# A change to a kernel

A Trainium2 kernel in Tile for eight cores. Each change is traced through the code before it is run; then its result is given, and at the end why.

## The inputs

From the reference program:

~~~python
kernel_name = 'mk_xattn_seq_d2_seqx_r2_5af85a'
~~~

The reference program's inputs, by name, type and shape, before any split over the cores:

~~~text
x: bfloat16 [16, 256, 512]
ctx_1024: bfloat16 [16, 256, 512]
L0_xattn_ln1_g: bfloat16 [512]
L0_xattn_ln1_b: bfloat16 [512]
L0_xattn_ln2_g: bfloat16 [512]
L0_xattn_ln2_b: bfloat16 [512]
L0_xattn_ln3_g: bfloat16 [512]
L0_xattn_ln3_b: bfloat16 [512]
L0_xattn_a1_wq: bfloat16 [512, 512]
L0_xattn_a1_wk: bfloat16 [512, 512]
L0_xattn_a1_wv: bfloat16 [512, 512]
L0_xattn_a1_wo: bfloat16 [512, 512]
L0_xattn_a1_bo: bfloat16 [512]
L0_xattn_a2_wq: bfloat16 [512, 512]
L0_xattn_a2_wk: bfloat16 [512, 512]
L0_xattn_a2_wv: bfloat16 [512, 512]
L0_xattn_a2_wo: bfloat16 [512, 512]
L0_xattn_a2_bo: bfloat16 [512]
L0_xattn_ff_w1: bfloat16 [512, 4096]
L0_xattn_ff_b1: bfloat16 [4096]
L0_xattn_ff_w2: bfloat16 [2048, 512]
L0_xattn_ff_b2: bfloat16 [512]
L0_xattn_d_q1: bfloat16 [1]
L0_xattn_d_k1: bfloat16 [1]
L0_xattn_d_v1: bfloat16 [1]
L0_xattn_d_w1: bfloat16 [1]
L0_xattn_d_q2: bfloat16 [1]
L0_xattn_d_k2: bfloat16 [1]
L0_xattn_d_v2: bfloat16 [1]
L0_xattn_d_w2: bfloat16 [1]
L1_xattn_ln1_w: bfloat16 [512]
L1_xattn_ln1_b: bfloat16 [512]
L1_xattn_ln2_w: bfloat16 [512]
L1_xattn_ln2_b: bfloat16 [512]
L1_xattn_Wq: bfloat16 [512, 512]
L1_xattn_bq: bfloat16 [512]
L1_xattn_Wk: bfloat16 [512, 512]
L1_xattn_bk: bfloat16 [512]
L1_xattn_Wv: bfloat16 [512, 512]
L1_xattn_bv: bfloat16 [512]
~~~

## The kernel

This version passes the check below.

~~~python
import concourse.tile as tile
from concourse import mybir
from concourse.masks import make_identity
from concourse.kernels.custom_comms.mesh import tile_mesh_allgather_device
F32 = mybir.dt.float32
BF = mybir.dt.bfloat16
F16 = mybir.dt.float16
I8 = mybir.dt.int8
I32 = mybir.dt.int32
A = mybir.AluOpType
AF = mybir.ActivationFunctionType
AX = mybir.AxisListType
D = 512
N = 256
NB = 2
SCALE0 = 32 ** -0.5
MAGIC = 1024.0
def input_shard_spec():
    s = ("core_a", "core_b", "hbm")
    return {"x": (s, None, None), "ctx_1024": (s, None, None)}
def kernel(tc, ins, outs):
    nc = tc.nc
    I = {k.replace("L0_xattn_", "a_").replace("L1_xattn_", "l_"): v for k, v in ins.items()}
    out = outs[0]
    with (
        tc.sbuf_pool(name="const", bufs=1) as cp,
        tc.sbuf_pool(name="work", bufs=2) as wp,
        tc.sbuf_pool(name="soft", bufs=3) as sp,
        tc.psum_pool(name="psS", bufs=2) as psS,
        tc.psum_pool(name="psM", bufs=2) as psM,
        tc.psum_pool(name="psA", bufs=1) as psA,
        tc.psum_pool(name="psT", bufs=1) as psT,
    ):
        def load_w(name, ncols=D, rows=D, tag=None):
            k = rows // 128
            t = cp.tile([128, k, ncols], BF, name=name, tag=tag or name)
            nc.sync.dma_start(out=t[:], in_=I[name][:, :].rearrange("(k p) n -> p k n", p=128))
            return t
        def kpn(ap):
            return ap.rearrange("(k p) n -> p k n", p=128)
        def load_T(ap, cols, name, tag=None):
            t = cp.tile([128, D // 128, cols], BF, name=name, tag=tag or name)
            nc.sync.dma_start_transpose(t[:], ap)
            return t
        x0 = [cp.tile([128, 2, D], BF, name=f"x0_{b}") for b in range(NB)]
        def load_x(b):
            nc.sync.dma_start(out=x0[b][:], in_=I["x"][b, :, :].rearrange("(t p) d -> p t d", p=128))
        early = ["a_ln1_g", "a_ln1_b"]
        rows = ["a_ln2_g", "a_ln2_b", "a_ln3_g", "a_ln3_b",
                "l_ln1_w", "l_ln1_b", "l_ln2_w", "l_ln2_b", "l_bq", "l_bk"]
        dn = ["a_d_q1", "a_d_k1", "a_d_v1", "a_d_w1", "a_d_q2", "a_d_k2", "a_d_v2", "a_d_w2"]
        prow0 = cp.tile([8, 128], BF, name="prow0")
        prow = cp.tile([72, 128], BF, name="prow")
        drow = cp.tile([1, 8], BF, name="drow")
        small = []
        for i, nme in enumerate(early):
            small.append((prow0[4 * i:4 * i + 4, :], I[nme][:].rearrange("(c p) -> c p", p=128)))
        for i, nme in enumerate(dn):
            small.append((drow[0:1, i:i + 1], I[nme][None, :]))
        bc = {}
        for nme in ("a_ff_b2", "l_bv"):
            bc[nme] = cp.tile([128, D], BF, name="bc_" + nme)
        for nme in ("a_a1_bo", "a_a2_bo"):
            bc[nme] = cp.tile([1, D], BF, name="br_" + nme)
            small.append((bc[nme][:], I[nme][None, :]))
        for i, nme in enumerate(rows):
            small.append((prow[4 * i:4 * i + 4, :], I[nme][:].rearrange("(c p) -> c p", p=128)))
        small.append((prow[40:72, :], I["a_ff_b1"][:].rearrange("(c p) -> c p", p=128)))
        for nme in ("a_ff_b2", "l_bv"):
            small.append((bc[nme][:], I[nme][None, :].to_broadcast([128, D])))
        small.reverse()
        def load_small(n):
            for _ in range(n):
                dst, src = small.pop()
                nc.sync.dma_start(out=dst, in_=src)
        ident = cp.tile([128, 128], BF, name="ident")
        make_identity(nc, ident[:])
        load_x(0)
        load_small(10)
        warm = psM.tile([128, 4, 128], F32, name="mm")
        for i in range(48):
            nc.tensor.matmul(warm[:, i % 4, :], ident[:], ident[:], start=True, stop=True)
        wq1 = load_w("a_a1_wq")
        load_x(1)
        wk1 = load_w("a_a1_wk")
        load_small(1)
        wv1 = load_w("a_a1_wv")
        load_small(4)
        ctxT = load_T(I["ctx_1024"][:, :, :].rearrange("b n d -> (b n) d"), NB * N, "ctxT")
        load_small(2)
        wk2 = load_w("a_a2_wk")
        load_small(2)
        wv2 = load_w("a_a2_wv")
        load_small(2)
        wo1 = load_w("a_a1_wo")
        load_small(2)
        wq2 = load_w("a_a2_wq")
        load_small(len(small))
        def load_ctx(ctx0, b):
            nc.sync.dma_start(out=ctx0[b][:], in_=I["ctx_1024"][b, :, :].rearrange("(t p) d -> p t d", p=128))
        def load_w1(w1, c, k):
            nc.sync.dma_start(out=w1[k][:, c], in_=I["a_ff_w1"][128 * k:128 * k + 128, c])
        def load_w2(w2, i):
            nc.sync.dma_start(out=w2[i][:], in_=kpn(I["a_ff_w2"][512 * i:512 * i + 512, :]))
        def late_loads(wo2, w1, w2, wkL, wvL, ctx0):
            late = [lambda: load_ctx(ctx0, 0),
                    lambda: nc.sync.dma_start_transpose(wkL[:], I["l_Wk"][:, :]),
                    lambda: nc.sync.dma_start_transpose(wvL[:], I["l_Wv"][:, :]),
                    lambda: load_ctx(ctx0, 1),
                    lambda: nc.sync.dma_start(out=wo2[:], in_=kpn(I["a_a2_wo"][:, :]))]
            for half in range(2):
                for i in (1, 0):
                    c = slice(2048 * i + 1024 * half, 2048 * i + 1024 * half + 1024)
                    for kk in (0, 2):
                        late.append(lambda c=c, kk=kk: (load_w1(w1, c, kk), load_w1(w1, c, kk + 1)))
            for i in range(4):
                late.append(lambda i=i: load_w2(w2, i))
            return late
        ones1 = cp.tile([1, 128], BF, name="ones1")
        nc.vector.memset(ones1[:], 1.0)
        m1024 = cp.tile([128, 1], BF, name="m1024")
        nc.vector.memset(m1024[:], -MAGIC)
        mhalf = cp.tile([128, 2], F32, name="mhalf")
        nc.vector.memset(mhalf[:], -0.5)
        epsc = cp.tile([128, 2], F32, name="epsc")
        nc.vector.memset(epsc[:], 1e-5)
        pc0_ps = psT.tile([128, 8], BF, name="tp")
        nc.tensor.transpose(pc0_ps[:], prow0[:], ident[0:8, 0:8])
        pc0 = cp.tile([128, 8], F32, name="pc0")
        nc.vector.tensor_copy(pc0[:], pc0_ps[:])
        pc = cp.tile([128, 72], F32, name="pc")
        col = {nme: pc0[:, 4 * i:4 * i + 4] for i, nme in enumerate(early)}
        col.update({nme: pc[:, 4 * i:4 * i + 4] for i, nme in enumerate(rows)})
        b1 = pc[:, 40:72]
        def late_params():
            pc_ps = psT.tile([128, 72], BF, name="tp")
            nc.tensor.transpose(pc_ps[:], prow[:], ident[0:72, 0:72])
            nc.vector.tensor_copy(pc[:], pc_ps[:])
        dps = psM.tile([128, 8], F32, name="mm")
        nc.tensor.matmul(dps[:], ones1[:], drow[:], start=True, stop=True)
        dd = cp.tile([128, 8], F32, name="dd")
        nc.vector.tensor_copy(dd[:], dps[:])
        dinv = cp.tile([128, 8], F32, name="dinv")
        nc.vector.reciprocal(dinv[:], dd[:])
        sc = cp.tile([128, 2], F32, name="sc")
        nsc = cp.tile([128, 2], F32, name="nsc")
        dwv = cp.tile([128, 2], F32, name="dwv")
        for i in range(2):
            o = 4 * i
            nc.vector.tensor_scalar(sc[:, i:i + 1], dd[:, o:o + 1], dd[:, o + 1:o + 2], SCALE0, A.mult, A.mult)
            nc.vector.tensor_scalar(nsc[:, i:i + 1], sc[:, i:i + 1], -1.0, None, A.mult)
            nc.vector.tensor_scalar(dwv[:, i:i + 1], dd[:, o + 2:o + 3], dd[:, o + 3:o + 4], None, A.mult)
        fl = cp.tile([128, 8], F32, name="fl")
        for i in range(2):
            nc.vector.tensor_scalar(fl[:, 2 * i:2 * i + 1], sc[:, i:i + 1], nsc[:, i:i + 1], 32.0 * 128 * 128, A.max, A.mult)
            nc.vector.tensor_scalar(fl[:, 2 * i:2 * i + 1], fl[:, 2 * i:2 * i + 1], 60.0, None, A.is_le)
            nc.vector.tensor_scalar(fl[:, 2 * i + 1:2 * i + 2], dd[:, 4 * i + 3:4 * i + 4], 254.5, 1.0, A.mult, A.is_ge)
        nc.vector.tensor_tensor(fl[:, 4:6], fl[:, 0:2], fl[:, 2:4], A.mult)
        fi = cp.tile([128, 1], I32, name="fi")
        nc.vector.tensor_tensor(fi[:], fl[:, 4:5], fl[:, 5:6], A.mult)
        def sreg(name, ap):
            r = nc.scalar.alloc_register(name)
            nc.scalar.reg_load(r, ap.bitcast(I32))
            return r
        rsc = [sreg(f"rsc{i}", sc[0:1, i:i + 1]) for i in range(2)]
        def ln_T(xt, g, bb, name, hT=None, acts=()):
            st = wp.tile([128, 2, 6], F32, name="st")
            mv = wp.tile([128, 2, 2], F32, name="mv")
            rs = wp.tile([128, 2], F32, name="rs")
            for t in range(2):
                nc.vector.bn_stats(st[:, t, :], xt[:, t, :])
            for t in range(2):
                nc.vector.bn_aggr(mv[:, t, :], st[:, t, :])
            nc.gpsimd.tensor_tensor(rs[:], mv[:, :, 1], epsc[:], A.add)
            nc.gpsimd.tensor_tensor(rs[:], rs[:], mhalf[:], A.pow)
            hn = wp.tile([128, 2, D], BF, name="hn")
            for t in range(2):
                nc.vector.tensor_scalar(hn[:, t, :], xt[:, t, :], mv[:, t, 0:1], rs[:, t:t + 1], A.subtract, A.mult)
            ps = psT.tile([128, 4, N], BF, name="tp")
            if hT is None:
                hT = wp.tile([128, 4, N], BF, name=name, tag="hT", bufs=2)
            for c in range(4):
                for t in range(2):
                    nc.tensor.transpose(ps[:, c, t * 128:(t + 1) * 128], hn[:, t, c * 128:(c + 1) * 128], ident[:])
            for c in range(4):
                if c in acts:
                    nc.scalar.activation(hT[:, c, :], ps[:, c, :], AF.Identity, scale=g[:, c:c + 1], bias=bb[:, c:c + 1])
                else:
                    nc.vector.tensor_scalar(hT[:, c, :], ps[:, c, :], g[:, c:c + 1], bb[:, c:c + 1], A.mult, A.add)
            return hT
        def proj_T(hT, w, evac):
            for m2 in range(2):
                ps = psM.tile([128, 2, N], F32, name="mm")
                for mm in range(2):
                    m = 2 * m2 + mm
                    for k in range(4):
                        nc.tensor.matmul(ps[:, mm, :], w[:, k, m * 128:(m + 1) * 128], hT[:, k, :],
                                         start=(k == 0), stop=(k == 3))
                evac(m2, ps)
        def proj_N(hT, w, evac, ks=(0, 1, 2, 3), brow=None):
            for t in range(2):
                ps = psM.tile([128, D], F32, name="mm")
                for k in ks:
                    nc.tensor.matmul(ps[:], hT[:, k, t * 128:(t + 1) * 128], w[:, k, :],
                                     start=(k == ks[0]), stop=(k == ks[3] and brow is None))
                if brow is not None:
                    nc.tensor.matmul(ps[:], ones1[:], brow[:], start=False, stop=True)
                evac(t, ps)
        def quant_to(dst, dcol, eng):
            def f(i, ps):
                q8 = wp.tile([128, 512], I8, name="q8", bufs=4)
                src = ps[:] if len(ps.shape) == 2 else ps[:].rearrange("p a b -> p (a b)")
                if eng[i % len(eng)] == "v":
                    first_q[0] = nc.vector.tensor_scalar(q8[:], src, dinv[:, dcol:dcol + 1], None, A.mult)
                else:
                    nc.scalar.activation(q8[:], src, AF.Copy, scale=dinv[:, dcol:dcol + 1])
                last_copy[0] = nc.gpsimd.tensor_copy(dst(i), q8[:])
            return f
        last_copy = [None]
        first_q = [None]
        last_act = [None]
        def q_proj(hT, w, dcol, name, eng):
            qT = wp.tile([128, 4, N], BF, name=name, tag=name[0] + "T", bufs=3 if name[0] == "q" else 4)
            proj_T(hT, w, quant_to(lambda i: qT[:, 2 * i:2 * i + 2, :].rearrange("p a b -> p (a b)"), dcol, eng))
            return qT
        def v_proj(hT, w, dcol, name, eng):
            v = wp.tile([128, 2, D], BF, name=name, tag="v", bufs=4)
            proj_N(hT, w, quant_to(lambda i: v[:, i, :], dcol, eng))
            cps = psA.tile([128, 4], F32, name="ao")
            for g in range(4):
                for kt in range(2):
                    nc.tensor.matmul(cps[:, g:g + 1], v[:, kt, g * 128:(g + 1) * 128], m1024[:],
                                     start=(kt == 0), stop=(kt == 1))
            cb = wp.tile([128, 4], F32, name=name + "cb")
            nc.vector.tensor_copy(cb[:], cps[:])
            return v, cb
        def attn0(aoT, qT, kT, v, cb, li, fast, late, hooks, flush=False):
            avs = []
            def av(g, PT):
                ao = psA.tile([128, N], F32, name="ao")
                for kt in range(2):
                    for h in range(4):
                        nc.tensor.matmul(ao[32 * h:32 * h + 32, :], v[:, kt, g * 128 + 32 * h:g * 128 + 32 * h + 32],
                                         PT[:, 2 * h + kt, :], start=(kt == 0), stop=(kt == 1),
                                         tile_position=(0, 32 * h))
                nc.vector.tensor_scalar(aoT[:, g, :], ao[:], cb[:, g:g + 1], dwv[:, li:li + 1], A.add, A.mult)
            for g in range(4):
                e = sp.tile([128, 2, 4, N], BF if fast else F16, name="e", bufs=3)
                sums = sp.tile([128, 2, 4], F32, name="sums")
                r = sp.tile([128, 2, 4], F32, name="r")
                for pr in range(2):
                    S = psS.tile([128, 2, 2, N], F32, name="S")
                    for qt in range(2):
                        for j in range(2):
                            ro = 32 * (2 * pr + j)
                            s_mm = nc.tensor.matmul(S[:, j, qt, :], qT[ro:ro + 32, g, qt * 128:(qt + 1) * 128],
                                             kT[ro:ro + 32, g, :], start=True, stop=True)
                    if not fast:
                        mx = sp.tile([128, 2, 2], F32, name="mx")
                        nm = sp.tile([128, 2, 2], F32, name="nm")
                        nc.vector.tensor_reduce(mx[:], S[:], AX.X, A.max)
                        nc.vector.tensor_scalar(nm[:], mx[:], nsc[:, li:li + 1], None, A.mult)
                    for j in range(2):
                        for qt in range(2):
                            h = 2 * pr + j
                            if fast:
                                last_act[0] = nc.scalar.activation(e[:, qt, h, :], S[:, j, qt, :], AF.Exp, scale=rsc[li],
                                                                   accum_out=sums[:, qt, h:h + 1])
                            else:
                                last_act[0] = nc.scalar.activation(e[:, qt, h, :], S[:, j, qt, :], AF.Exp, bias=nm[:, j, qt:qt + 1],
                                                     scale=sc[:, li:li + 1], accum_out=sums[:, qt, h:h + 1])
                nc.vector.tensor_scalar(r[:], sums[:], dd[:, 4 * li + 3:4 * li + 4], None, A.mult)
                nc.vector.reciprocal(r[:], r[:])
                P = sp.tile([128, 2, 4, N], F16, name="P", bufs=3)
                PT = sp.tile([128, 8, N], F16, name="PT", bufs=3)
                for qt in range(2):
                    for h in range(4):
                        eng = nc.gpsimd if h == 3 else nc.vector
                        eng.tensor_scalar(P[:, qt, h, :], e[:, qt, h, :], r[:, qt, h:h + 1], MAGIC, A.mult, A.add)
                    flat = P[:, qt, :, :].rearrange("p a b -> p (a b)")
                    if not fast:
                        nc.vector.tensor_scalar(flat, flat, MAGIC + 255.0, MAGIC, A.min, A.max)
                    tr = nc.sync.dma_start_transpose(PT[:, :, qt * 128:(qt + 1) * 128], flat)
                    if late and qt == 1 and (not flush or g in (0, 3)):
                        with tc.issue_after(tr.ins):
                            late.pop(0)()
                            while flush and g == 3 and late:
                                late.pop(0)()
                avs.append(lambda g=g, PT=PT: av(g, PT))
                with tc.issue_after(s_mm.ins):
                    for f in hooks[g] + avs[:len(avs) - 2]:
                        f()
                avs = avs[-2:]
            return avs
        def bias_res(xt, bname, xb):
            for t in range(2):
                nc.gpsimd.tensor_tensor(xb[:, t, :], xt[:, t, :], bc[bname][:], A.add)
            return xb
        def o_proj(aoT, wo, brow, x, x1):
            proj_N(aoT, wo, lambda t, ps: nc.vector.tensor_tensor(x1[:, t, :], ps[:], x[:, t, :], A.add), (3, 2, 1, 0), brow)
        def ffn_up(hT, b, w1, hooks):
            act = [sp.tile([128, 8, N], BF, name=f"act{b}{i}", tag="eP"[b], bufs=3) for i in range(2)]
            for hc in range(16):
                ps = psM.tile([128, 2, N], F32, name="mm")
                for s in (1, 0):
                    for k in range(4):
                        o = s * 2048 + hc * 128
                        mm = nc.tensor.matmul(ps[:, s, :], w1[k][:, o:o + 128], hT[:, k, :],
                                         start=(k == 0), stop=(k == 3))
                gl = wp.tile([128, N], BF, name="gl", tag="q8", bufs=4)
                with tc.issue_after(last_act[0].ins):
                    ga = nc.scalar.activation(gl[:], ps[:, 1, :], AF.Gelu, bias=b1[:, 16 + hc:17 + hc])
                nc.vector.scalar_tensor_tensor(act[hc // 8][:, hc % 8, :], ps[:, 0, :], b1[:, hc:hc + 1], gl[:], A.add, A.mult)
                if hc in hooks:
                    with tc.issue_after(mm.ins):
                        hooks[hc]()
            last_act[0] = ga
            return act
        def ffn_down(act, x3, w2):
            for t in range(2):
                ps = psM.tile([128, D], F32, name="mm")
                for hc in range(16):
                    nc.tensor.matmul(ps[:], act[hc // 8][:, hc % 8, t * 128:(t + 1) * 128], w2[hc // 4][:, hc % 4, :],
                                     start=(hc == 0), stop=(hc == 15))
                nc.vector.tensor_tensor(x3[:, t, :], ps[:], x3[:, t, :], A.add)
        def k_L(hT, kT, wkL):
            def ev(i, ps):
                for mm in range(2):
                    m = 2 * i + mm
                    nc.scalar.activation(kT[:, m, :], ps[:, mm, :], AF.Identity, bias=col["l_bk"][:, m:m + 1])
            proj_T(hT, wkL, ev)
        def q_L(x, t, wqL):
            st = wp.tile([128, 6], F32, name="stL")
            mv = wp.tile([128, 2], F32, name="mvL")
            rs = wp.tile([128, 1], F32, name="rsL")
            nc.vector.bn_stats(st[:], x[:, t, :])
            nc.vector.bn_aggr(mv[:], st[:])
            nc.gpsimd.tensor_tensor(rs[:], mv[:, 1:2], epsc[:, 0:1], A.add)
            nc.gpsimd.tensor_tensor(rs[:], rs[:], mhalf[:, 0:1], A.pow)
            hn = wp.tile([128, D], BF, name="hnL", tag="hn")
            nc.vector.tensor_scalar(hn[:], x[:, t, :], mv[:, 0:1], rs[:], A.subtract, A.mult)
            ps = psM.tile([128, 4, 128], BF, name="mm")
            for c in range(4):
                nc.tensor.transpose(ps[:, c, :], hn[:, c * 128:(c + 1) * 128], ident[:])
            hT = wp.tile([128, 4, 128], BF, name="hLT", tag="hT", bufs=2)
            g, bb = col["l_ln1_w"], col["l_ln1_b"]
            for c in range(4):
                nc.vector.tensor_scalar(hT[:, c, :], ps[:, c, :], g[:, c:c + 1], bb[:, c:c + 1], A.mult, A.add)
            nc.gpsimd.tensor_tensor(x[:, t, :], x[:, t, :], bc["l_bv"][:], A.add)
            qT = wp.tile([128, 4, 128], BF, name="qLT", tag="qT", bufs=3)
            pq = psM.tile([128, 4, 128], F32, name="mm")
            for m in range(4):
                for k in range(4):
                    nc.tensor.matmul(pq[:, m, :], wqL[:, k, m * 128:(m + 1) * 128], hT[:, k, :],
                                     start=(k == 0), stop=(k == 3))
            for m in range(4):
                nc.scalar.activation(qT[:, m, :], pq[:, m, :], AF.Identity, bias=col["l_bq"][:, m:m + 1])
            return qT
        def v_L(hT, v, wvL):
            proj_N(hT, wvL, lambda t, ps: nc.scalar.activation(v[:, t, :], ps[:], AF.Copy))
            return v
        def attnL(qT, kT, v, x, t, mine, done):
            for cc in range(2):
                S = psS.tile([128, 2, 2, N], F32, name="S")
                for ci in range(2):
                    for j in range(2):
                        ro = 64 * j
                        nc.tensor.matmul(S[:, j, ci, :], qT[ro:ro + 64, 2 * cc + ci, :],
                                         kT[ro:ro + 64, 2 * cc + ci, :], start=True, stop=True)
                mx = sp.tile([128, 2, 2], F32, name="mx")
                nm = sp.tile([128, 2, 2], F32, name="nm")
                sums = sp.tile([128, 2, 2], F32, name="sumsL")
                r = sp.tile([128, 2, 2], F32, name="rL")
                nc.vector.tensor_reduce(mx[:], S[:], AX.X, A.max)
                nc.vector.tensor_scalar(nm[:], mx[:], -0.125, None, A.mult)
                e = sp.tile([128, 2, 2, N], BF, name="eL", tag="PT", bufs=3)
                for ci in range(2):
                    for j in range(2):
                        with tc.issue_after(last_act[0].ins):
                            nc.scalar.activation(e[:, ci, j, :], S[:, j, ci, :], AF.Exp, bias=nm[:, j, ci:ci + 1],
                                                 scale=0.125, accum_out=sums[:, ci, j:j + 1])
                tp = psT.tile([128, 4, 2, 128], BF, name="tp")
                for ci in range(2):
                    for j in range(2):
                        for kt in range(2):
                            nc.tensor.transpose(tp[:, 2 * ci + j, kt, :], e[:, ci, j, kt * 128:(kt + 1) * 128], ident[:])
                eT = sp.tile([128, 4, 2, 128], BF, name="eT", tag="e", bufs=3)
                for ci in range(2):
                    src = tp[:, 2 * ci:2 * ci + 2, :, :].rearrange("p a b c -> p (a b c)")
                    dst = eT[:, 2 * ci:2 * ci + 2, :, :].rearrange("p a b c -> p (a b c)")
                    if ci:
                        nc.vector.tensor_copy(dst, src)
                    else:
                        nc.scalar.activation(dst, src, AF.Copy)
                o = psA.tile([128, 4, 64], F32, name="ao")
                for hh in range(4):
                    for kt in range(2):
                        h = 4 * cc + hh
                        nc.tensor.matmul(o[:, hh, :], eT[:, hh, kt, :], v[:, kt, h * 64:(h + 1) * 64],
                                         start=(kt == 0), stop=(kt == 1))
                nc.vector.reciprocal(r[:], sums[:])
                on = sp.tile([128, 4, 64], F32, name="on", tag="P", bufs=3)
                nc.vector.tensor_tensor(on[:], o[:], r[:].rearrange("p a b -> p (a b)").unsqueeze(2).to_broadcast([128, 4, 64]), A.mult)
                hs = slice(256 * cc, 256 * cc + 256)
                nc.vector.tensor_tensor(mine[:, hs], on[:].rearrange("p h d -> p (h d)"), x[:, t, hs], A.add)
                done(cc)
        def pre1(hT, eng):
            qT = q_proj(hT, wq1, 0, "q1T", "v")
            kT = q_proj(hT, wk1, 1, "k1T", eng)
            v, cb = v_proj(hT, wv1, 2, "v1", eng)
            return qT, kT, v, cb
        def ln1(b):
            return ln_T(x0[b], col["a_ln1_g"], col["a_ln1_b"], "h1T")
        def kv2(b):
            hT = ctxT[:, :, b * N:(b + 1) * N]
            kT = q_proj(hT, wk2, 5, "k2T", "a")
            v, cb = v_proj(hT, wv2, 6, "v2", "a")
            return kT, v, cb
        def kvL(b, wkL, wvL, ctx0):
            hT = ln_T(ctx0[b], col["l_ln2_w"], col["l_ln2_b"], "hcT")
            k_L(hT, kl[b][0], wkL)
            v_L(hT, kl[b][1], wvL)
        a1 = [None] * 2
        p1 = [None] * 2
        k2 = [None] * 2
        kl = [(cp.tile([128, 4, N], BF, name=f"kLT{b}"), cp.tile([128, 2, D], BF, name=f"vL{b}")) for b in range(NB)]
        q2 = [None] * 2
        x1 = [None] * 2
        a2 = [None] * 2
        x2 = [cp.tile([128, 2, D], F32, name=f"x2_{b}") for b in range(NB)]
        def post1(b):
            x1[b] = wp.tile([128, 2, D], F32, name="x1")
            o_proj(a1[b], wo1, bc["a_a1_bo"], x0[b], x1[b])
            hT = ln_T(x1[b], col["a_ln2_g"], col["a_ln2_b"], "h2T", acts=(1, 3))
            q2[b] = q_proj(hT, wq2, 4, "q2T", "va")
        def post2(b, wo2):
            o_proj(a2[b], wo2, bc["a_a2_bo"], x1[b], x2[b])
            ln_T(x2[b], col["a_ln3_g"], col["a_ln3_b"], "h3T", h3[b], acts=(1, 3))
        h3 = [cp.tile([128, 4, N], BF, name=f"h3T{b}") for b in range(NB)]
        h1 = ln1(0)
        flag = nc.values_load(fi[0:1, 0:1], min_val=0, max_val=1)
        def gather(b, t, mine, every, cols):
            tile_mesh_allgather_device(tc, every[:], mine, "R p f -> S p R f", replica_groups=[list(range(8))])
            nc.sync.dma_start(
                out=out[:, :, :].rearrange("(r b) (t p) d -> p r (b t) d", r=8, t=2)[:, :, 2 * b + t, cols],
                in_=every[:])
        def lastL(b, t, qT):
            mine = wp.tile([128, D], BF, name=f"mine{b}{t}", tag="x1")
            i = 2 * b + t
            if i < 3:
                every = cp.tile([128, 8, D], BF, name=f"every{i}", tag=f"big{i}")
                attnL(qT, *kl[b], x2[b], t, mine,
                      lambda cc: gather(b, t, mine[:], every, slice(0, D)) if cc else None)
            else:
                every = [cp.tile([128, 8, 256], BF, name=f"every{i}{cc}", tag=("big3", "wkL")[cc]) for cc in range(2)]
                attnL(qT, *kl[b], x2[b], t, mine,
                      lambda cc: gather(b, t, mine[:, 256 * cc:256 * cc + 256], every[cc], slice(256 * cc, 256 * cc + 256)))
        def arm(fast):
            wo2 = cp.tile([128, 4, D], BF, name="wo2")
            w1 = [cp.tile([128, 4096], BF, name=f"w1_{i}", tag=f"big{i}") for i in range(4)]
            w2 = [cp.tile([128, 4, D], BF, name=f"w2_{i}") for i in range(4)]
            wkL = cp.tile([128, 4, D], BF, name="wkL")
            wvL = cp.tile([128, 4, D], BF, name="wvL")
            ctx0 = [cp.tile([128, 2, D], BF, name=f"ctx_{b}") for b in range(NB)]
            rest = late_loads(wo2, w1, w2, wkL, wvL, ctx0)
            none = [[], [], [], []]
            def new_ao(a, b):
                a[b] = wp.tile([128, 4, N], BF, name="aoT")
                return a[b]
            p1[0] = pre1(h1, "a")
            q_done = first_q[0]
            av = attn0(new_ao(a1, 0), *p1[0], 0, fast, rest, none)
            with tc.issue_after(q_done.ins):
                h11 = ln1(1)
            p1[1] = pre1(h11, "v")
            late_params()
            k2[0] = kv2(0)
            av = attn0(new_ao(a1, 1), *p1[1], 0, fast, rest, [[], [av[0]], [av[1], lambda: post1(0)], []])
            def kv2_1():
                k2[1] = kv2(1)
            av = attn0(new_ao(a2, 0), q2[0], *k2[0], 1, fast, rest, [[], [av[0]], [av[1], lambda: post1(1)], [kv2_1]])
            kvL(0, wkL, wvL, ctx0)
            av = attn0(new_ao(a2, 1), q2[1], *k2[1], 1, fast, rest, [[], [av[0]], [av[1], lambda: post2(0, wo2)], []], flush=True)
            act = [None] * 2
            act[0] = ffn_up(h3[0], 0, w1, {1: av[0], 3: av[1], 5: lambda: post2(1, wo2)})
            kvL(1, wkL, wvL, ctx0)
            wqL = cp.tile([128, 4, D], BF, name="wqL", tag="wo2")
            nc.sync.dma_start_transpose(wqL[:], I["l_Wq"][:, :])
            bias_res(x2[0], "a_ff_b2", x2[0])
            ffn_down(act[0], x2[0], w2)
            bias_res(x2[1], "a_ff_b2", x2[1])
            act[1] = ffn_up(h3[1], 1, w1, {})
            qL = [q_L(x2[0], t, wqL) for t in range(2)]
            lastL(0, 0, qL[0])
            lastL(0, 1, qL[1])
            ffn_down(act[1], x2[1], w2)
            q1L = [q_L(x2[1], t, wqL) for t in range(2)]
            for t in range(2):
                lastL(1, t, q1L[t])
        with tc.If(flag == 1) as cmp:
            arm(True)
        with cmp.Else():
            arm(False)
~~~

## The check

Each version is built for the chip and then run in the instruction-level simulator with its race detector on. The run must end, and the outputs must be finite and agree with the reference within bounds. A version can fail by a data race, a semaphore race, a deadlock, NaN or inf, wrong values, a read of memory that it has not written, or a refusal by the build. The simulator fills memory that was never written with NaN and refuses most reads of bytes that still belong to an earlier tile. Tile gives a tile its slot at its first write; tiles of one tag take their slots in the order in which the code first writes them, while other ready work may be reordered; a deadlock over slots is found when the kernel is built.

## Change 1, to the kernel above

~~~diff
--- before.py
+++ after.py
@@ -201,12 +201,12 @@
             for t in range(2):
                 ps = psM.tile([128, D], F32, name="mm")
                 for k in ks:
-                    nc.tensor.matmul(ps[:], hT[:, k, t * 128:(t + 1) * 128], w[:, k, :],
+                    last_mm[0] = nc.tensor.matmul(ps[:], hT[:, k, t * 128:(t + 1) * 128], w[:, k, :],
                                      start=(k == ks[0]), stop=(k == ks[3] and brow is None))
                 if brow is not None:
                     nc.tensor.matmul(ps[:], ones1[:], brow[:], start=False, stop=True)
                 evac(t, ps)
-        def quant_to(dst, dcol, eng):
+        def quant_to(dst, dcol, eng, copy=nc.gpsimd):
             def f(i, ps):
                 q8 = wp.tile([128, 512], I8, name="q8", bufs=4)
                 src = ps[:] if len(ps.shape) == 2 else ps[:].rearrange("p a b -> p (a b)")
@@ -214,14 +214,14 @@
                     first_q[0] = nc.vector.tensor_scalar(q8[:], src, dinv[:, dcol:dcol + 1], None, A.mult)
                 else:
                     nc.scalar.activation(q8[:], src, AF.Copy, scale=dinv[:, dcol:dcol + 1])
-                last_copy[0] = nc.gpsimd.tensor_copy(dst(i), q8[:])
+                copy.tensor_copy(dst(i), q8[:])
             return f
-        last_copy = [None]
+        last_mm = [None]
         first_q = [None]
         last_act = [None]
-        def q_proj(hT, w, dcol, name, eng):
+        def q_proj(hT, w, dcol, name, eng, copy=nc.gpsimd):
             qT = wp.tile([128, 4, N], BF, name=name, tag=name[0] + "T", bufs=3 if name[0] == "q" else 4)
-            proj_T(hT, w, quant_to(lambda i: qT[:, 2 * i:2 * i + 2, :].rearrange("p a b -> p (a b)"), dcol, eng))
+            proj_T(hT, w, quant_to(lambda i: qT[:, 2 * i:2 * i + 2, :].rearrange("p a b -> p (a b)"), dcol, eng, copy))
             return qT
         def v_proj(hT, w, dcol, name, eng):
             v = wp.tile([128, 2, D], BF, name=name, tag="v", bufs=4)
@@ -410,7 +410,7 @@
             v, cb = v_proj(hT, wv1, 2, "v1", eng)
             return qT, kT, v, cb
         def ln1(b):
-            return ln_T(x0[b], col["a_ln1_g"], col["a_ln1_b"], "h1T")
+            return ln_T(x0[b], col["a_ln1_g"], col["a_ln1_b"], "h1T", h3[b])
         def kv2(b):
             hT = ctxT[:, :, b * N:(b + 1) * N]
             kT = q_proj(hT, wk2, 5, "k2T", "a")
@@ -428,11 +428,14 @@
         x1 = [None] * 2
         a2 = [None] * 2
         x2 = [cp.tile([128, 2, D], F32, name=f"x2_{b}") for b in range(NB)]
+        h2 = [None] * 2
         def post1(b):
             x1[b] = wp.tile([128, 2, D], F32, name="x1")
             o_proj(a1[b], wo1, bc["a_a1_bo"], x0[b], x1[b])
-            hT = ln_T(x1[b], col["a_ln2_g"], col["a_ln2_b"], "h2T", acts=(1, 3))
-            q2[b] = q_proj(hT, wq2, 4, "q2T", "va")
+            h2[b] = ln_T(x1[b], col["a_ln2_g"], col["a_ln2_b"], "h2T", acts=(1, 3))
+        def q2p(b):
+            with tc.issue_after(last_mm[0].ins):
+                q2[b] = q_proj(h2[b], wq2, 4, "q2T", "va", copy=nc.vector)
         def post2(b, wo2):
             o_proj(a2[b], wo2, bc["a_a2_bo"], x1[b], x2[b])
             ln_T(x2[b], col["a_ln3_g"], col["a_ln3_b"], "h3T", h3[b], acts=(1, 3))
@@ -475,12 +478,13 @@
             p1[1] = pre1(h11, "v")
             late_params()
             k2[0] = kv2(0)
-            av = attn0(new_ao(a1, 1), *p1[1], 0, fast, rest, [[], [av[0]], [av[1], lambda: post1(0)], []])
             def kv2_1():
                 k2[1] = kv2(1)
-            av = attn0(new_ao(a2, 0), q2[0], *k2[0], 1, fast, rest, [[], [av[0]], [av[1], lambda: post1(1)], [kv2_1]])
-            kvL(0, wkL, wvL, ctx0)
-            av = attn0(new_ao(a2, 1), q2[1], *k2[1], 1, fast, rest, [[], [av[0]], [av[1], lambda: post2(0, wo2)], []], flush=True)
+            def kvL_0():
+                kvL(0, wkL, wvL, ctx0)
+            av = attn0(new_ao(a1, 1), *p1[1], 0, fast, rest, [[], [av[0]], [av[1], lambda: post1(0)], [kv2_1, lambda: q2p(0)]])
+            av = attn0(new_ao(a2, 0), q2[0], *k2[0], 1, fast, rest, [[], [av[0]], [av[1], lambda: post1(1)], [kvL_0, lambda: q2p(1)]])
+            av = attn0(new_ao(a2, 1), q2[1], *k2[1], 1, fast, rest, [[av[0]], [av[1], lambda: post2(0, wo2)], [], []], flush=True)
             act = [None] * 2
             act[0] = ffn_up(h3[0], 0, w1, {1: av[0], 3: av[1], 5: lambda: post2(1, wo2)})
             kvL(1, wkL, wvL, ctx0)
~~~

### Trace

1. The hunks, in order.
   - `proj_N` records its k-loop matmul in `last_mm[0]`.
   - `quant_to` and `q_proj` gain `copy=nc.gpsimd`, and `last_copy` goes (tags `q8`, `qT`).
   - `ln1` writes into `h3[b]` instead of an `hT` tile.
   - `post1` stops after `h2[b]`. The new `q2p(b)` does the q projection under `issue_after(last_mm[0].ins)`, with Vector copies.
   - `kv2_1` moves to hook 3 of the second attention, and `kvL(0)` to hook 3 of the third.
   - In the fourth attention, the leftover `av`s and `post2(0)` move one group earlier.

2. Are the new names bound before use? `last_mm = [None]` runs at kernel level before any `proj_N` call, and the closure looks it up at call time. `q2p(0)` follows `kv2_1` in one hook list. `kv2_1` runs `v_proj`, which runs `proj_N`, so `last_mm[0]` is that matmul. `q2p(1)` follows `kvL_0`, whose `v_L` also runs `proj_N`. In the second arm both are traced again first, so no instruction of the other arm is named. `last_copy` has no other use in the printed code. `h3` is bound before `h1 = ln1(0)`.

3. Are the Python values ready when the arguments are evaluated? `attn0(new_ao(a2, 0), q2[0], *k2[0], ...)` is evaluated after the second call returned, and that call ran hook 3 at g=3, so `q2[0]` is set; `k2[0]` comes from `kv2(0)`. For the fourth call, `k2[1]` was set in the second attention and `q2[1]` in hook 3 of the third. `h2[0]` is set in hook 2 and `h2[1]` in hook 2 of the next, each one group before its `q2p`.

4. `h3[b]` now has two lives. The life of h1 is: `ln1(0)` writes `h3[0]`, and the matmuls in `pre1` read it. The second write comes from `post2(0)` in the fourth attention, and `ffn_up` reads that. Both go through one tile, so Tile sees the write after read. `h3[1]` goes the same way: `h11 = ln1(1)`, `pre1(h11, "v")`, then `post2(1)`. Shapes agree: [128, 4, 256] BF in both roles.

5. Could the If trouble that tile? `h1` is written before `tc.If` and read in both arms, and arm True later overwrites `h3[0]` in the trace before arm False reads it. At run time only one arm executes, so the value read in either arm is h1. The order needed is PE after the Vector writes made before the If. Whether the dependency history in the Else still reaches those writes depends on how Tile joins branches, and those lines are not printed. This stays a residual risk, with nothing printed that breaks it.

6. Tag `hT`, bufs=2, has first writes h2[0], h2[1], hcT0, hcT1, then hLT. hcT0 in `kvL_0` needs the slot of h2[0], whose last readers are the matmuls of `q2p(0)`, one attention earlier. hcT1 needs either slot back: hcT0 is read last in `kvL_0`, and h2[1] in `q2p(1)` right after it; `kvL(1)` comes only after `ffn_up`. The longer life of h2 therefore fits two slots.

7. Other tags. `qT`, bufs=3: q1(0), q1(1), q2(0), q2(1), then the four qLT. The fourth needs q1(0), finished with the first attention. `kT` and `v`, bufs=4: the four keys and four values take one slot each, so moving `kv2_1` earlier waits on nothing. The `v2cb` tiles are two for two slots. `aoT`, bufs=2: a2[0] needs a1[0], read by `post1(0)` in the second attention; a2[1] needs a1[1], read by `post1(1)` in the third. `x1` holds two.

8. Tag `PT`, bufs=3. `avs[:len(avs) - 2]` gives nothing at g=0 and g=1, av0 at g=2 and av1 at g=3, leaving av2 and av3. In the next attention the g=1 `PT` needs the slot freed by the leftover `av[0]`. In the second and third calls that is coded in hook 1, after the transpose, but `av[0]` waits only for the `s_mm` of g=1 and older data, so PE work can pass the blocked DMA. In the fourth call `av[0]` is in hook 0, before the need, and the demand eases.

9. Could `ao` (one slot) close a cycle with `kv2_1`? Its `cps` now precedes av1 of the second attention, and the g=0 `PT` of the third needs av1. `kv2_1` needs `ctxT`, `wk2`, `wv2`, `psM` and `q8` slots. Its `psM` predecessors are the tiles of `post1(0)`, which needs a1[0], completed by `av[1]` earlier in hook 2. None of that needs a later `PT`. `kvL_0` uses no `ao` at all.

10. The `issue_after` edges: `q2p` matmuls wait for the last V matmul coded just before them. That matmul depends on `psM` slots and V inputs, not on the q2 that its `q2p` is about to write. Nested inside the edge to `s_mm`, all these edges point backward in the code, so they form no loop among themselves.

11. Loads for `kvL_0`: the first attention pops ctx 0, wkL, wvL and ctx 1, in `late_loads` order. They are written before hook 3 of the third attention. `late_params()` has filled `pc` for `l_ln2` and `l_bk`. Total pops: 17 entries, 12 in three attentions, then one at g=0 and four at g=3; unchanged. `wo2` is the fifth, before the earlier `post2(0)`.

12. `post2(0)` at hook 1 of the fourth call needs all four columns of a2[0]: av0 and av1 ran in the third call, `av[0]` in hook 0, `av[1]` just before. Complete. The remaining `av`s of a2[1] still go to `ffn_up` hooks 1 and 3, with `post2(1)` at 5.

13. Is `nc.vector.tensor_copy(dst, q8)` legal? It is int8 SBUF to BF SBUF, partition 0 to partition 0, single source. The Trainium skill's page on VectorE lists copy and cast among its operations. The integers are at most 8 bits, exact in BF, so values match the former Pool copy. PSUM banks are unchanged: `psS` 4, `psM` 2, `psA` 1, `psT` 1, eight in all.

14. Weighing: no slot cycle, unset name or stale read appears. The riskiest new access is the read of `h3[0]` in the arms after its write before the If; keeping one `h3[b]` tile through `pre1` and `post2` gives Tile the ordering. The forecast is a pass, with branch handling of `h3[0]` and scheduler slot order as the remaining doubt.

Verdict before the run: it passes the check (chance of passing: 80 in 100).

### Result

The version passed the check.

## Why change 1 passed

A near version deadlocked:

~~~text
concourse.bass_interp.DeadlockException: Deadlock detected!
Tile wqL_1887 (needed by I-1888, InstDmaTransposeAnt from kernel.py::492) is waiting for a slot of tag 'wo2' of pool 'const' (bufs=1); all of that tag's slots are held by wo2_310.
Tile hcT_1266 (needed by I-1275, InstTensorScalarPtr from kernel.py::189) is waiting for a slot of tag 'hT' of pool 'work' (bufs=2); all of that tag's slots are held by h1T_282, h2T_1193.
If the tiles on a line above must be live at the same time, raise bufs= for their tag or give some of them another tag.
[cut]
~~~

From that version to this one:

~~~diff
--- before.py
+++ after.py
@@ -411,5 +411,5 @@
             return qT, kT, v, cb
         def ln1(b):
-            return ln_T(x0[b], col["a_ln1_g"], col["a_ln1_b"], "h1T")
+            return ln_T(x0[b], col["a_ln1_g"], col["a_ln1_b"], "h1T", h3[b])
         def kv2(b):
             hT = ctxT[:, :, b * N:(b + 1) * N]
~~~

The weakest place is tag `hT` (`bufs=2`) at `[kvL_0, lambda: q2p(1)]`. There `h2[1]` stays live across `kvL_0`, whose `ln_T` needs a slot for hcT. `q2p(1)`, the last reader of `h2[1]`, is issued after `last_mm[0]`, a `v_L` matmul that reads hcT.

What keeps it right is `"h1T", h3[b]`: h1 no longer occupies an `hT` slot, so hcT takes the slot of `h2[0]`, already read by `q2p(0)` an attention earlier.

The near version differs only in that line. Its message has `hcT_1266` waiting with both slots held by `h1T_282` and `h2T_1193`. Id 282 precedes `wo2_310`, the arm's first tile, so this is `h1 = ln1(0)`, written before `tc.If` and read by both arms. A tile's release depends on all its accessors, so arm True cannot free it (likely; the message shows the hold, not the reason). One slot then remained: hcT waits for `h2[1]`, its reader for hcT.

The earlier passing kernel had the same held h1, but `post1` ran `q_proj` at once, so one rotating slot sufficed. The `wqL`/`wo2` line is likely a consequence: `post2`, which reads wo2, comes later. The deciding rule is slot release, from Tile's description and the message.

On a chip. No chip run of this version is shown, and a pass in the simulator leaves that open.

The trace in hindsight. Step 6 decided it: "The longer life of h2 therefore fits two slots" is the closing count, and it recounts correctly with h1 off the tag. It did not say that h1, written before `tc.If`, would otherwise hold one of those slots through the arm, so the purpose of the `h3[b]` line went unnamed. Step 14 ranked the access order of `h3[0]` as the riskiest point, while the near run shows the slot was. For step 13, the Trainium skill's architecture overview and advanced-details pages list a cast among VectorE's operations, so the point itself stands. Step 5 rested on unprinted branch handling; the pass settles its doubt about `h3[0]` only for the arm that the run took, which is not shown. The build, which covers both arms, settles the scheduler slot doubt of step 14. The 17 loads split as 12, 1 and 4, as step 11 says.

To carry over. When a change lengthens a tile's life across another first write of its tag, count the tag's slots with any tile written before a `tc.If` and read in both arms as held throughout the arm.
